# Causal masking in the second layer's attention pass, with the layout of the shared mask constants

A Trainium2 kernel in Tile, reviewed for correctness before it was run.

## The reference

~~~python
import numpy as np
import jax
import jax.numpy as jnp
def _softmax(x, axis=-1):
    return jax.nn.softmax(x, axis=axis)
def _gelu(x):
    return jax.nn.gelu(x, approximate=True)
def _silu(x):
    return jax.nn.silu(x)
def _sigmoid(x):
    return jax.nn.sigmoid(x)
def _layernorm(x, axis=-1, eps=1e-05):
    m = jnp.mean(x, axis=axis, keepdims=True)
    v = jnp.var(x, axis=axis, keepdims=True)
    return (x - m) / jnp.sqrt(v + eps)
def _scatter_add(tgt, idx, src, axis=0):
    return tgt.at[idx].add(src)
def _segment_sum(src, seg, n):
    return jax.ops.segment_sum(src, seg, n)
kernel_name = 'mk_seq_postln_d2_jaxref_r8_f10104'
def setup_inputs(seed: int=0):
    np.random.seed(seed)
    _w = jnp.asarray
    def _L0_attn_setup():
        import jax, jax.numpy as jnp
        import numpy as np
        import math
        H = 16
        KV = 8
        D = 128
        HID = 256
        LAYER_IDX = 1
        LAMBDA_INIT = 0.8 - 0.6 * math.exp(-0.3 * LAYER_IDX)
        EPS = 1e-05
        key = jax.random.key(seed)
        ks = jax.random.split(key, 8)
        B, S = (2, 256)
        op_size = H * D + 2 * KV * D
        return {'hidden_states': jax.random.normal(ks[0], (B, S, HID), jnp.float32), 'Wqkv_w': jax.random.normal(ks[1], (op_size, HID), jnp.float32) * 0.02, 'Wqkv_b': jnp.zeros((op_size,), jnp.float32), 'lambda_q1': jax.random.normal(ks[2], (D,), jnp.float32) * 0.1, 'lambda_k1': jax.random.normal(ks[3], (D,), jnp.float32) * 0.1, 'lambda_q2': jax.random.normal(ks[4], (D,), jnp.float32) * 0.1, 'lambda_k2': jax.random.normal(ks[5], (D,), jnp.float32) * 0.1, 'subln_w': jnp.ones((2 * D,), jnp.float32), 'out_w': jax.random.normal(ks[6], (HID, H * D), jnp.float32) * 0.02, 'out_b': jnp.zeros((HID,), jnp.float32)}
    _L0_attn_in = _L0_attn_setup()
    def _L0_ffn_setup():
        import jax, jax.numpy as jnp
        import numpy as np
        B, S, D, H = (4, 256, 256, 1024)
        def fwht(x):
            orig_shape = x.shape
            n = orig_shape[-1]
            x = x.reshape(-1, n)
            h = 1
            while h < n:
                xb = x.reshape(-1, n // (2 * h), 2, h)
                a = xb[:, :, 0, :]
                b = xb[:, :, 1, :]
                x = jnp.stack([a + b, a - b], axis=2).reshape(-1, n)
                h *= 2
            scale = jnp.asarray(1.0 / np.sqrt(n), dtype=x.dtype)
            return (x * scale).reshape(orig_shape)
        key = jax.random.key(seed)
        kx, k1, k2, k3 = jax.random.split(key, 4)
        x = jax.random.normal(kx, (B, S, D), dtype=jnp.float32)
        W1 = jax.random.normal(k1, (H, D), dtype=jnp.float32) * (1.0 / np.sqrt(D))
        W2 = jax.random.normal(k2, (D, H), dtype=jnp.float32) * (1.0 / np.sqrt(H))
        W3 = jax.random.normal(k3, (H, D), dtype=jnp.float32) * (1.0 / np.sqrt(D))
        return {'x': x, 'W1': W1, 'W2': W2, 'W3': W3}
    _L0_ffn_in = _L0_ffn_setup()
    def _L1_attn_setup():
        import math
        import jax, jax.numpy as jnp
        import numpy as np
        NUM_HEAD = 16
        EMB = 256
        HEAD_DIM = EMB // NUM_HEAD
        B, T = (2, 256)
        def get_slopes(n):
            start = 2 ** (-2 ** (-(math.log2(n) - 3)))
            return np.array([start * start ** i for i in range(n)], dtype=np.float32)
        key = jax.random.key(seed)
        ks = jax.random.split(key, 5)
        x = jax.random.normal(ks[0], (B, T, EMB), jnp.float32)
        def w(k, scale=0.02):
            return jax.random.normal(k, (EMB, EMB), jnp.float32) * scale
        return {'x': x, 'Wq': w(ks[1]), 'bq': jnp.zeros((EMB,), jnp.float32), 'Wk': w(ks[2]), 'bk': jnp.zeros((EMB,), jnp.float32), 'Wv': w(ks[3]), 'bv': jnp.zeros((EMB,), jnp.float32), 'Wo': w(ks[4], scale=0.02 / math.sqrt(24)), 'bo': jnp.zeros((EMB,), jnp.float32)}
    _L1_attn_in = _L1_attn_setup()
    def _L1_ffn_setup():
        import jax, jax.numpy as jnp
        import numpy as np
        B, S, D = (2, 256, 256)
        E = 8
        TOPK = 2
        H_SHARED = 1024
        H_ROUTED = 128
        STD = 0.02
        key = jax.random.key(seed)
        ks = jax.random.split(key, 7)
        return {'x': jax.random.normal(ks[0], (B, S, D), jnp.float32), 'w12': jax.random.normal(ks[1], (E, 2 * H_ROUTED, D), jnp.float32) * STD, 'w3': jax.random.normal(ks[2], (E, D, H_ROUTED), jnp.float32) * STD, 'router_w': jax.random.normal(ks[3], (E, D), jnp.float32) * STD, 'expert_bias': jnp.zeros((E,), jnp.float32), 'sw1': jax.random.normal(ks[4], (H_SHARED, D), jnp.float32) * STD, 'sw2': jax.random.normal(ks[5], (H_SHARED, D), jnp.float32) * STD, 'sw3': jax.random.normal(ks[6], (D, H_SHARED), jnp.float32) * STD}
    _L1_ffn_in = _L1_ffn_setup()
    _d = {'L0_attn_hidden_states': _L0_attn_in['hidden_states'], 'L0_attn_Wqkv_w': _L0_attn_in['Wqkv_w'], 'L0_attn_Wqkv_b': _L0_attn_in['Wqkv_b'], 'L0_attn_lambda_q1': _L0_attn_in['lambda_q1'], 'L0_attn_lambda_k1': _L0_attn_in['lambda_k1'], 'L0_attn_lambda_q2': _L0_attn_in['lambda_q2'], 'L0_attn_lambda_k2': _L0_attn_in['lambda_k2'], 'L0_attn_subln_w': _L0_attn_in['subln_w'], 'L0_attn_out_w': _L0_attn_in['out_w'], 'L0_attn_out_b': _L0_attn_in['out_b'], 'L0_ffn_W1': _L0_ffn_in['W1'], 'L0_ffn_W2': _L0_ffn_in['W2'], 'L0_ffn_W3': _L0_ffn_in['W3'], 'L1_attn_Wq': _L1_attn_in['Wq'], 'L1_attn_bq': _L1_attn_in['bq'], 'L1_attn_Wk': _L1_attn_in['Wk'], 'L1_attn_bk': _L1_attn_in['bk'], 'L1_attn_Wv': _L1_attn_in['Wv'], 'L1_attn_bv': _L1_attn_in['bv'], 'L1_attn_Wo': _L1_attn_in['Wo'], 'L1_attn_bo': _L1_attn_in['bo'], 'L1_ffn_w12': _L1_ffn_in['w12'], 'L1_ffn_w3': _L1_ffn_in['w3'], 'L1_ffn_router_w': _L1_ffn_in['router_w'], 'L1_ffn_expert_bias': _L1_ffn_in['expert_bias'], 'L1_ffn_sw1': _L1_ffn_in['sw1'], 'L1_ffn_sw2': _L1_ffn_in['sw2'], 'L1_ffn_sw3': _L1_ffn_in['sw3']}
    _x0 = _d['L0_attn_hidden_states']
    _d['L0_attn_hidden_states'] = jax.random.normal(jax.random.fold_in(jax.random.key(seed), 1), (2, 1024, 256), dtype=_x0.dtype)
    del _x0
    return _d
def reference(L0_attn_hidden_states, L0_attn_Wqkv_w, L0_attn_Wqkv_b, L0_attn_lambda_q1, L0_attn_lambda_k1, L0_attn_lambda_q2, L0_attn_lambda_k2, L0_attn_subln_w, L0_attn_out_w, L0_attn_out_b, L0_ffn_W1, L0_ffn_W2, L0_ffn_W3, L1_attn_Wq, L1_attn_bq, L1_attn_Wk, L1_attn_bk, L1_attn_Wv, L1_attn_bv, L1_attn_Wo, L1_attn_bo, L1_ffn_w12, L1_ffn_w3, L1_ffn_router_w, L1_ffn_expert_bias, L1_ffn_sw1, L1_ffn_sw2, L1_ffn_sw3):
    def _L0_attn_ref(hidden_states, Wqkv_w, Wqkv_b, lambda_q1, lambda_k1, lambda_q2, lambda_k2, subln_w, out_w, out_b):
        import jax, jax.numpy as jnp
        import numpy as np
        import math
        H = 16
        KV = 8
        D = 128
        HID = 256
        LAYER_IDX = 1
        LAMBDA_INIT = 0.8 - 0.6 * math.exp(-0.3 * LAYER_IDX)
        EPS = 1e-05
        B, S, _ = hidden_states.shape
        qkv = hidden_states @ Wqkv_w.T + Wqkv_b
        q, k, v = jnp.split(qkv, [H * D, H * D + KV * D], axis=-1)
        q = q.reshape(B, S, H // 2, 2, D)
        k = k.reshape(B, S, KV // 2, 2, D)
        v = v.reshape(B, S, KV // 2, 2 * D)
        rep = H // KV
        k = jnp.repeat(k, rep, axis=2)
        v = jnp.repeat(v, rep, axis=2)
        scale = D ** (-0.5)
        causal = jnp.tril(jnp.ones((S, S), bool))
        neg = jnp.finfo(jnp.float32).min
        def attn_map(qi, ki):
            s = jnp.einsum('bqhd,bkhd->bhqk', qi, ki) * scale
            s = jnp.where(causal, s, neg)
            return jax.nn.softmax(s, axis=-1)
        p1 = attn_map(q[:, :, :, 0], k[:, :, :, 0])
        p2 = attn_map(q[:, :, :, 1], k[:, :, :, 1])
        lam1 = jnp.exp(jnp.sum(lambda_q1 * lambda_k1))
        lam2 = jnp.exp(jnp.sum(lambda_q2 * lambda_k2))
        lam = lam1 - lam2 + LAMBDA_INIT
        p = p1 - lam * p2
        o = jnp.einsum('bhqk,bkhe->bqhe', p, v)
        rms = jax.lax.rsqrt(jnp.mean(o * o, axis=-1, keepdims=True) + EPS)
        o = o * rms * subln_w
        o = o * (1.0 - LAMBDA_INIT)
        o = o.reshape(B, S, H * D)
        return o @ out_w.T + out_b
    def _L0_ffn_ref(x, W1, W2, W3):
        import jax, jax.numpy as jnp
        import numpy as np
        B, S, D, H = (4, 256, 256, 1024)
        def fwht(x):
            orig_shape = x.shape
            n = orig_shape[-1]
            x = x.reshape(-1, n)
            h = 1
            while h < n:
                xb = x.reshape(-1, n // (2 * h), 2, h)
                a = xb[:, :, 0, :]
                b = xb[:, :, 1, :]
                x = jnp.stack([a + b, a - b], axis=2).reshape(-1, n)
                h *= 2
            scale = jnp.asarray(1.0 / np.sqrt(n), dtype=x.dtype)
            return (x * scale).reshape(orig_shape)
        up_gate = jnp.einsum('bsd,hd->bsh', x, W1)
        up_lin = jnp.einsum('bsd,hd->bsh', x, W3)
        hidden = jax.nn.silu(up_gate) * up_lin
        hidden = fwht(hidden)
        out = jnp.einsum('bsh,dh->bsd', hidden, W2)
        return out
    def _L1_attn_ref(x, Wq, bq, Wk, bk, Wv, bv, Wo, bo):
        import math
        import jax, jax.numpy as jnp
        import numpy as np
        NUM_HEAD = 16
        EMB = 256
        HEAD_DIM = EMB // NUM_HEAD
        B, T = (2, 256)
        def get_slopes(n):
            start = 2 ** (-2 ** (-(math.log2(n) - 3)))
            return np.array([start * start ** i for i in range(n)], dtype=np.float32)
        Bx, Tx, C = x.shape
        slopes = jnp.asarray(get_slopes(NUM_HEAD))
        def split_heads(y):
            return y.reshape(Bx, Tx, NUM_HEAD, HEAD_DIM).transpose(0, 2, 1, 3)
        q = split_heads(x @ Wq + bq)
        k = split_heads(x @ Wk + bk)
        v = split_heads(x @ Wv + bv)
        attn = jnp.einsum('bhqd,bhkd->bhqk', q, k) / jnp.sqrt(jnp.float32(HEAD_DIM))
        alibi = -slopes[:, None, None] * (Tx - 1 - jnp.arange(Tx, dtype=jnp.float32))[None, None, :]
        attn = attn + alibi
        causal = jnp.tril(jnp.ones((Tx, Tx), dtype=bool))[None, None]
        attn = jnp.where(causal, attn, jnp.finfo(jnp.float32).min)
        p = jax.nn.softmax(attn, axis=-1)
        out = jnp.einsum('bhqk,bhkd->bhqd', p, v).transpose(0, 2, 1, 3).reshape(Bx, Tx, C)
        return out @ Wo + bo
    def _L1_ffn_ref(x, w12, w3, router_w, expert_bias, sw1, sw2, sw3):
        import jax, jax.numpy as jnp
        import numpy as np
        B, S, D = (2, 256, 256)
        E = 8
        TOPK = 2
        H_SHARED = 1024
        H_ROUTED = 128
        STD = 0.02
        b, s, d = x.shape
        g = x @ sw1.T
        u = x @ sw2.T
        shared_out = jax.nn.silu(g) * u @ sw3.T
        scores = jax.nn.sigmoid(x @ router_w.T)
        selection_scores = scores + expert_bias
        _, top_idx = jax.lax.top_k(selection_scores, TOPK)
        top_scores = jnp.take_along_axis(scores, top_idx, axis=-1)
        top_scores = top_scores / (top_scores.sum(-1, keepdims=True) + 1e-09)
        flat_x = x.reshape(-1, d)
        T = flat_x.shape[0]
        flat_idx = top_idx.reshape(T, TOPK)
        flat_sc = top_scores.reshape(T, TOPK)
        combine = jnp.zeros((T, E), x.dtype).at[jnp.arange(T)[:, None], flat_idx].add(flat_sc)
        h12 = jnp.einsum('td,ehd->teh', flat_x, w12)
        h1, h2 = jnp.split(h12, 2, axis=-1)
        h = jax.nn.silu(h1) * h2
        out_e = jnp.einsum('teh,edh->ted', h, w3)
        routed_out = jnp.einsum('ted,te->td', out_e, combine).reshape(b, s, d)
        return shared_out + routed_out
    x = L0_attn_hidden_states
    x = _layernorm(x + _L0_attn_ref(x, L0_attn_Wqkv_w, L0_attn_Wqkv_b, L0_attn_lambda_q1, L0_attn_lambda_k1, L0_attn_lambda_q2, L0_attn_lambda_k2, L0_attn_subln_w, L0_attn_out_w, L0_attn_out_b), axis=-1)
    x = _layernorm(x + _L0_ffn_ref(x, L0_ffn_W1, L0_ffn_W2, L0_ffn_W3), axis=-1)
    x = _layernorm(x + _L1_attn_ref(x, L1_attn_Wq, L1_attn_bq, L1_attn_Wk, L1_attn_bk, L1_attn_Wv, L1_attn_bv, L1_attn_Wo, L1_attn_bo), axis=-1)
    x = _layernorm(x + _L1_ffn_ref(x, L1_ffn_w12, L1_ffn_w3, L1_ffn_router_w, L1_ffn_expert_bias, L1_ffn_sw1, L1_ffn_sw2, L1_ffn_sw3), axis=-1)
    return x
_drawn_inputs = setup_inputs
def setup_inputs(seed=0):
    import zlib
    import numpy as np
    out = dict(_drawn_inputs(seed))
    spreads = {'L0_attn_Wqkv_b': (0.0, 0.1),
     'L0_attn_subln_w': (1.0, 0.2),
     'L0_attn_out_b': (0.0, 0.1),
     'L1_attn_bq': (0.0, 0.8),
     'L1_attn_bk': (0.0, 2.0),
     'L1_attn_bv': (0.0, 0.8),
     'L1_attn_bo': (0.0, 0.1),
     'L1_ffn_expert_bias': (0.0, 0.8)}
    factors = {'L0_attn_lambda_q1': 4.586,
     'L0_attn_lambda_k1': 8.0,
     'L0_attn_lambda_q2': 200.0,
     'L0_attn_lambda_k2': 3.009,
     'L1_attn_Wq': 8.0,
     'L1_attn_Wk': 8.0,
     'L1_attn_Wv': 5.286,
     'L1_attn_Wo': 4.31,
     'L1_ffn_w12': 6.304,
     'L1_ffn_w3': 5.985,
     'L1_ffn_router_w': 8.0,
     'L1_ffn_sw1': 5.053,
     'L1_ffn_sw2': 4.94,
     'L1_ffn_sw3': 4.939}
    for name, (base, spread) in spreads.items():
        noise = np.random.default_rng([zlib.crc32(name.encode()), seed]).standard_normal(out[name].shape)
        drawn = base * np.exp(spread * noise) if base else spread * noise
        out[name] = jnp.asarray(drawn.astype(out[name].dtype))
    for name, factor in factors.items():
        out[name] = (out[name] * factor).astype(out[name].dtype)
    return out
~~~

## The kernel before

This version produced NaN or inf:

~~~text
NonfiniteError: dt.float32@sk_8451_set:[[1024, 128], [1, 1024]]_acted has 8 nonfinite elements, 0.006103515625%
~~~

~~~python
import math
from collections import deque
from contextlib import ExitStack
import concourse.bass as bass
import concourse.tile as tile
from concourse import mybir
from concourse.masks import make_identity
from concourse._compat import with_exitstack
F32 = mybir.dt.float32
F32R = mybir.dt.float32r
AF = mybir.ActivationFunctionType
ALU = mybir.AluOpType
AX = mybir.AxisListType
PSUM = bass.MemoryType.PSUM
P = 128
B, S, D = 2, 1024, 256
NT = B * S
NCH = NT // P
NB = NT // 512
CB = S // P
EPS = 1e-5
NEG = -1.0e30
G = 4
HD = 128
LAMBDA_INIT = 0.8 - 0.6 * math.exp(-0.3 * 1)
QSCALE = HD ** -0.5
FF = 1024
NF = FF // P
NH, DH = 16, 16
NTL = 4
RP = DH + 1
RS = 4 * RP
RM = RS + 2
E = 8
@with_exitstack
def block_kernel(ctx: ExitStack, tc: tile.TileContext, t: dict, out: bass.AP):
    nc = tc.nc
    const = ctx.enter_context(tc.tile_pool(name="const", bufs=1))
    xpool = ctx.enter_context(tc.tile_pool(name="xpool", bufs=1))
    xtp = ctx.enter_context(tc.tile_pool(name="xtp", bufs=4))
    small = ctx.enter_context(tc.tile_pool(name="small", bufs=4))
    wf = ctx.enter_context(tc.tile_pool(name="wf", bufs=1))
    ps = ctx.enter_context(tc.tile_pool(name="ps", bufs=2, space=PSUM))
    def ps_wide(name):
        return ps.tile([P, 2, 512], F32, tag="s", name=name, bufs=2)
    def ps_bank(name):
        return ps.tile([P, 512], F32, tag="m", name=name, bufs=4)
    xs = []
    for c in range(NCH):
        xc = xpool.tile([P, D], F32, tag=f"x{c}", name=f"x{c}")
        nc.sync.dma_start(out=xc, in_=t["x"][c * P : (c + 1) * P, :])
        xs.append(xc)
    ident = const.tile([P, P], F32, tag="ident", name="ident")
    make_identity(nc, ident)
    mask_qk = const.tile([P, 2, P], F32, tag="mask_qk", name="mask_qk")
    nc.gpsimd.memset(mask_qk, 0.0)
    nc.gpsimd.affine_select(
        out=mask_qk, in_=mask_qk, compare_op=ALU.is_ge, fill=NEG, base=0,
        pattern=[[0, 2], [-1, P]], channel_multiplier=1,
    )
    mask_kq = const.tile([P, 2, P], F32, tag="mask_kq", name="mask_kq")
    nc.gpsimd.memset(mask_kq, 0.0)
    nc.gpsimd.affine_select(
        out=mask_kq, in_=mask_kq, compare_op=ALU.is_ge, fill=NEG, base=0,
        pattern=[[0, 2], [1, P]], channel_multiplier=-1,
    )
    neg_half = const.tile([P, 2], F32, tag="neg_half", name="neg_half")
    nc.gpsimd.memset(neg_half, -0.5)
    def load(pool, shape, src, name, tag=None, bufs=None):
        w = pool.tile(shape, F32, tag=tag or name, name=name, bufs=bufs)
        nc.sync.dma_start(out=w, in_=src)
        return w
    def rsqrt(dst, src, scale, n):
        nc.gpsimd.tensor_scalar(dst, src, scale, EPS, ALU.mult, ALU.add)
        nc.gpsimd.tensor_tensor(dst, dst, neg_half[:, :n], ALU.pow)
    def layernorm(xc, dst=None):
        st = small.tile([P, 6], F32, tag="ln_st", name="ln_st")
        nc.vector.bn_stats(st, xc)
        mv = small.tile([P, 2], F32, tag="ln_mv", name="ln_mv")
        nc.vector.bn_aggr(mv, st)
        rs = small.tile([P, 1], F32, tag="ln_rs", name="ln_rs")
        rsqrt(rs, mv[:, 1:2], 1.0, 1)
        nc.vector.tensor_scalar(
            xc if dst is None else dst, xc, mv[:, 0:1], rs, ALU.subtract, ALU.mult
        )
    def transposed(blk):
        xt = xtp.tile([P, 2, 512], F32, tag="xt", name=f"xt{blk}")
        for kc in range(2):
            pt = ps_bank("pxt")
            for c in range(4):
                nc.tensor.transpose(
                    pt[:, c * P : (c + 1) * P],
                    xs[blk * 4 + c][:, kc * P : (kc + 1) * P],
                    ident,
                )
            if kc == 0:
                nc.scalar.copy(xt[:, kc, :], pt)
            else:
                nc.vector.tensor_copy(xt[:, kc, :], pt)
        return xt
    def project(dst, w, cols, xt):
        for kc in range(2):
            nc.tensor.matmul(
                dst, lhsT=w[:, kc, cols], rhs=xt[:, kc, :], start=kc == 0, stop=kc == 1
            )
    l0 = ExitStack()
    wgp = l0.enter_context(tc.tile_pool(name="wgp", bufs=2))
    l0c = l0.enter_context(tc.tile_pool(name="l0c", bufs=1))
    qkv = l0.enter_context(tc.tile_pool(name="qkv", bufs=2))
    wk = l0.enter_context(tc.tile_pool(name="wk", bufs=2))
    def load_group(g):
        return load(wgp, [P, 2, 1024], t["wqkv"][g], f"wg{g}", tag="wg")
    wg_next = load_group(0)
    bqk = load(l0c, [P, 24], t["bqk"], "bqk")
    bv = load(l0c, [P, 1024], t["bv"].partition_broadcast(P), "bv")
    lam4 = load(l0c, [P, 4, HD], t["lam"].partition_broadcast(P), "lam4")
    outw = load(l0c, [P, 16, D], t["outw"].rearrange("(c p) n -> p c n", p=P), "outw")
    sub = load(l0c, [P, 2], t["subln"], "sub")
    outb = load(const, [P, D], t["outb"].partition_broadcast(P), "outb")
    w1 = load(wf, [P, 2, FF], t["w1"].rearrange("(k p) f -> p k f", p=P), "w1", tag="wa")
    w3 = load(wf, [P, 2, FF], t["w3"].rearrange("(k p) f -> p k f", p=P), "w3", tag="wb")
    had = load(l0c, [P, P], t["had"], "had")
    bqs = l0c.tile([P, 16], F32, tag="bqs", name="bqs")
    nc.vector.tensor_scalar(bqs, bqk[:, :16], QSCALE, None, ALU.mult)
    lprod = l0c.tile([P, 2, HD], F32, tag="lprod", name="lprod")
    nc.vector.tensor_tensor(lprod, lam4[:, 0:2, :], lam4[:, 2:4, :], ALU.mult)
    lsum = l0c.tile([P, 2], F32, tag="lsum", name="lsum")
    nc.vector.tensor_reduce(lsum, lprod, AX.X, ALU.add)
    lexp = l0c.tile([P, 2], F32, tag="lexp", name="lexp")
    nc.scalar.activation(lexp, lsum, AF.Exp)
    neglam = l0c.tile([P, 1], F32, tag="neglam", name="neglam")
    nc.vector.scalar_tensor_tensor(
        neglam, lexp[:, 1:2], LAMBDA_INIT, lexp[:, 0:1], ALU.subtract, ALU.subtract
    )
    outw_v = outw.rearrange("p (h e) n -> p h e n", e=2)
    for e in range(2):
        nc.gpsimd.tensor_scalar(
            outw_v[:, :, e, :], outw_v[:, :, e, :], sub[:, e : e + 1],
            1.0 - LAMBDA_INIT, ALU.mult, ALU.mult,
        )
    xts = [transposed(blk) for blk in range(NB)]
    for c in range(NCH):
        nc.gpsimd.tensor_tensor(xs[c], xs[c], outb, ALU.add)
    def hadamard_w2():
        raw = qkv.tile([P, NF, D], F32, tag="q", name="w2raw", bufs=3)
        nc.sync.dma_start(out=raw, in_=t["w2"].rearrange("(c p) n -> p c n", p=P))
        tmp = qkv.tile([P, NF, D], F32, tag="q", name="w2tmp", bufs=3)
        dst = wf.tile([P, NF, D], F32, tag="wc", name="w2h")
        for f2 in range(NF // 2):
            pw = ps_bank("pw2")
            for i in range(2):
                nc.tensor.matmul(
                    pw[:, i * D : (i + 1) * D], lhsT=had, rhs=raw[:, 2 * f2 + i, :],
                    start=True, stop=True,
                )
            nc.scalar.copy(
                tmp[:, 2 * f2 : 2 * f2 + 2, :].rearrange("p c n -> p (c n)"), pw
            )
        src, to = tmp, dst
        for h in (1, 2, 4):
            sv = src.rearrange("p (a two h) n -> p a two (h n)", two=2, h=h)
            tv = to.rearrange("p (a two h) n -> p a two (h n)", two=2, h=h)
            nc.gpsimd.tensor_tensor(tv[:, :, 0], sv[:, :, 0], sv[:, :, 1], ALU.add)
            nc.gpsimd.tensor_tensor(tv[:, :, 1], sv[:, :, 0], sv[:, :, 1], ALU.subtract)
            src, to = to, src
        return dst
    def l0_project(g, b, wg):
        qs = []
        for hh in range(2):
            q = qkv.tile([P, 2, S], F32, tag="q", name=f"q{g}{b}{hh}", bufs=3)
            for m in range(2):
                i = 2 * hh + m
                for n in range(2):
                    pq = ps_bank("pq")
                    project(pq, wg, bass.ts(i, P), xts[2 * b + n])
                    nc.scalar.activation(
                        q[:, m, n * 512 : (n + 1) * 512], pq, AF.Identity,
                        bias=bqs[:, 4 * g + i : 4 * g + i + 1], scale=QSCALE,
                    )
            qs.append(q)
        k = qkv.tile([P, 2, S], F32, tag="k", name=f"k{g}{b}")
        for m in range(2):
            for n in range(2):
                pk = ps_bank("pk")
                project(pk, wg, bass.ds(512 + m * P, P), xts[2 * b + n])
                j = 16 + 2 * g + m
                nc.vector.tensor_scalar(
                    k[:, m, n * 512 : (n + 1) * 512], pk, bqk[:, j : j + 1], None, ALU.add
                )
        v = qkv.tile([P, CB, D], F32, tag="v", name=f"v{g}{b}")
        for c in range(CB):
            pv = ps_bank("pv")
            xt = xts[2 * b + c // 4]
            for kc in range(2):
                nc.tensor.matmul(
                    pv[:, :D], lhsT=xt[:, kc, bass.ts(c % 4, P)],
                    rhs=wg[:, kc, 768:1024], start=kc == 0, stop=kc == 1,
                )
            nc.vector.tensor_tensor(
                v[:, c, :], pv[:, :D], bv[:, g * D : (g + 1) * D], ALU.add
            )
        return qs, k, v
    def l0_scores(q, k, qi, hh, r1):
        w = (qi + 1) * P
        es = []
        ssum = small.tile([P, 2], F32, tag="ssum", name="ssum")
        for m in range(2):
            sc = ps_wide("sc")
            scf = sc.rearrange("p a n -> p (a n)")
            for k0 in range(0, w, 512):
                k1 = min(k0 + 512, w)
                nc.tensor.matmul(
                    scf[:, k0:k1], lhsT=q[:, m, bass.ts(qi, P)], rhs=k[:, m, k0:k1],
                    start=True, stop=True,
                )
            nc.vector.tensor_tensor(
                scf[:, w - P : w], scf[:, w - P : w], mask_qk[:, 0, :], ALU.add
            )
            nm = small.tile([P, 1], F32, tag="nm", name="nm")
            nc.vector.tensor_reduce(nm, scf[:, :w], AX.X, ALU.max, negate=True)
            e = wk.tile([P, S], F32, tag=f"e{m}", name=f"e{m}")
            nc.scalar.activation(
                e[:, :w], scf[:, :w], AF.Exp, bias=nm, accum_out=ssum[:, m : m + 1]
            )
            es.append(e)
        rr = small.tile([P, 2], F32, tag="rr", name="rr")
        nc.vector.reciprocal(rr, ssum)
        cf = small.tile([P, 1], F32, tag="cf", name="cf")
        nc.vector.tensor_scalar(
            cf, ssum[:, 0:1], neglam, rr[:, 1:2], ALU.mult, ALU.mult
        )
        nc.vector.tensor_copy(r1[:, hh : hh + 1], rr[:, 0:1])
        nc.vector.scalar_tensor_tensor(
            es[0][:, :w], es[1][:, :w], cf, es[0][:, :w], ALU.mult, ALU.add
        )
        return es[0]
    def l0_values(p, v, qi, hh, po):
        pT = wk.tile([P, S], F32, tag="pT", name="pT")
        for k0 in range(0, qi + 1, 4):
            n = min(4, qi + 1 - k0)
            pt = ps_bank("ppt")
            for i in range(n):
                nc.tensor.transpose(pt[:, bass.ts(i, P)], p[:, bass.ts(k0 + i, P)], ident)
            if k0 == 0:
                nc.scalar.copy(pT[:, : n * P], pt[:, : n * P])
            else:
                nc.vector.tensor_copy(pT[:, k0 * P : (k0 + n) * P], pt[:, : n * P])
        for kc in range(qi + 1):
            nc.tensor.matmul(
                po[:, hh * D : (hh + 1) * D], lhsT=pT[:, bass.ts(kc, P)], rhs=v[:, kc, :],
                start=kc == 0, stop=kc == qi,
            )
    def l0_out(g, c, po, r1):
        ss = small.tile([P, 2], F32, tag="ss", name="ss")
        sq = wk.tile([P, D], F32, tag="sq", name="sq")
        for hh in range(2):
            nc.scalar.activation(
                sq, po[:, hh * D : (hh + 1) * D], AF.Square,
                scale=r1[:, hh : hh + 1], accum_out=ss[:, hh : hh + 1],
            )
        rs = small.tile([P, 2], F32, tag="rs", name="rs")
        rsqrt(rs, ss, 1.0 / D, 2)
        nc.gpsimd.tensor_tensor(rs, rs, r1, ALU.mult)
        on = wk.tile([P, 4, P], F32, tag="on", name="on")
        for hh in range(2):
            nc.vector.tensor_scalar(
                on[:, 2 * hh : 2 * hh + 2, :].rearrange("p c n -> p (c n)"),
                po[:, hh * D : (hh + 1) * D], rs[:, hh : hh + 1], None, ALU.mult,
            )
        pt = ps_bank("pot")
        for i in range(4):
            nc.tensor.transpose(pt[:, bass.ts(i, P)], on[:, i, :], ident)
        oT = wk.tile([P, 4, P], F32, tag="oT", name="oT")
        nc.scalar.copy(oT.rearrange("p c n -> p (c n)"), pt)
        py = ps_bank("py")
        for i in range(4):
            nc.tensor.matmul(
                py[:, :D], lhsT=oT[:, i, :], rhs=outw[:, 4 * g + i, :],
                start=i == 0, stop=i == 3,
            )
        nc.vector.tensor_tensor(xs[c], xs[c], py[:, :D], ALU.add)
        if g == G - 1:
            layernorm(xs[c])
    values, outs = deque(), deque()
    w2h = None
    for g in range(G):
        wg = wg_next
        if g + 1 < G:
            wg_next = load_group(g + 1)
        for b in range(B):
            if g == 1 and b == 0:
                w2h = hadamard_w2()
            qs, k, v = l0_project(g, b, wg)
            for qi in range(CB):
                r1 = small.tile([P, 2], F32, tag="r1", name="r1")
                hold = {}
                for hh in range(2):
                    p = l0_scores(qs[hh], k, qi, hh, r1)
                    if values:
                        values.popleft()()
                    if outs and hh == 1:
                        outs.popleft()()
                    def step(p=p, v=v, qi=qi, hh=hh, hold=hold, g=g, b=b, r1=r1):
                        if hh == 0:
                            hold["po"] = ps_bank("po")
                        l0_values(p, v, qi, hh, hold["po"])
                        if hh == 1:
                            outs.append(lambda: l0_out(g, b * CB + qi, hold["po"], r1))
                    values.append(step)
    while values:
        values.popleft()()
    while outs:
        outs.popleft()()
    l0.close()
    wl = ctx.enter_context(tc.tile_pool(name="wl", bufs=1))
    wq = load(wl, [P, 2, 512], t["wq"].rearrange("(k p) f -> p k f", p=P), "wq")
    wkk = load(wl, [P, 2, 512], t["wk"].rearrange("(k p) f -> p k f", p=P), "wkk")
    wv = load(wl, [P, 2, D], t["wv"].rearrange("(k p) f -> p k f", p=P), "wv")
    wo = load(wl, [P, 2, D], t["wo"].rearrange("(k p) f -> p k f", p=P), "wo")
    bq1 = load(wl, [P, NTL], t["bq1"], "bq1")
    bk1 = load(wl, [P, NTL], t["bk1"], "bk1")
    slope = load(wl, [P, NTL], t["slope"], "slope")
    bv1 = load(wl, [P, D], t["bv1"].partition_broadcast(P), "bv1")
    bo1 = load(wl, [P, D], t["bo1"].partition_broadcast(P), "bo1")
    wr = load(wl, [P, 2, E], t["wr"].rearrange("(k p) e -> p k e", p=P), "wr")
    be = load(wl, [P, E], t["be"].partition_broadcast(P), "be")
    def gated(hp, wp, tag, n, wa, cols_a, wb, cols_b, xt):
        hT = hp.tile([P, n, 512], F32, tag=tag, name=tag)
        for f in range(n):
            pg = ps_wide("pg")
            project(pg[:, 0, :], wa, cols_a(f), xt)
            project(pg[:, 1, :], wb, cols_b(f), xt)
            sg = wp.tile([P, 512], F32, tag="sg", name="sg")
            nc.scalar.activation(sg, pg[:, 0, :], AF.Sigmoid)
            nc.vector.tensor_tensor(sg, sg, pg[:, 0, :], ALU.mult)
            nc.vector.tensor_tensor(hT[:, f, :], sg, pg[:, 1, :], ALU.mult)
        return hT
    with tc.tile_pool(name="h0p", bufs=2) as hp, tc.tile_pool(name="f0p", bufs=3) as wp:
        def f0_down(blk, hT):
            for c in range(4):
                po = ps_bank("pd")
                for f in range(NF):
                    nc.tensor.matmul(
                        po[:, :D], lhsT=hT[:, f, bass.ts(c, P)], rhs=w2h[:, f, :],
                        start=f == 0, stop=f == NF - 1,
                    )
                xc = xs[4 * blk + c]
                nc.vector.tensor_tensor(xc, xc, po[:, :D], ALU.add)
                layernorm(xc)
        prev = None
        for blk in range(NB):
            xt = transposed(blk)
            hT = gated(
                hp, wp, "h", NF, w1, lambda f: bass.ts(f, P), w3, lambda f: bass.ts(f, P), xt
            )
            if prev is not None:
                f0_down(*prev)
            prev = (blk, hT)
        f0_down(*prev)
    sw1 = load(wf, [P, 2, FF], t["sw1"].rearrange("(k p) f -> p k f", p=P), "sw1", tag="wa")
    sw2 = load(wf, [P, 2, FF], t["sw2"].rearrange("(k p) f -> p k f", p=P), "sw2", tag="wb")
    sw3 = load(wf, [P, NF, D], t["sw3"].rearrange("(c p) n -> p c n", p=P), "sw3", tag="wc")
    with ExitStack() as l1:
        l1c = l1.enter_context(tc.tile_pool(name="l1c", bufs=1))
        qk1 = l1.enter_context(tc.tile_pool(name="qk1", bufs=2))
        w1p = l1.enter_context(tc.tile_pool(name="w1p", bufs=2))
        pos = l1c.tile([P, S], F32, tag="pos", name="pos")
        nc.gpsimd.iota(
            pos, pattern=[[1, S]], base=-(S - 1), channel_multiplier=0,
            allow_small_or_imprecise_dtypes=True,
        )
        identr = l1c.tile([P, P], F32R, tag="identr", name="identr")
        nc.vector.tensor_copy(identr, ident)
        maskr = l1c.tile([P, P], F32R, tag="maskr", name="maskr")
        nc.vector.tensor_copy(maskr, mask_qk[:, 0, :])
        va = l1c.tile([P, CB, NH, 32], F32, tag="va", name="va")
        nc.gpsimd.memset(va, 0.0)
        nc.gpsimd.memset(va[:, :, :, DH : DH + 1], 1.0)
        stacks = []
        for i in range(2):
            qs_ = l1c.tile([P, 4, S], F32R, tag=f"qs{i}", name=f"qs{i}")
            ks_ = l1c.tile([P, 4, S], F32R, tag=f"ks{i}", name=f"ks{i}")
            nc.gpsimd.memset(ks_[64:96, :, :].bitcast(F32), 1.0)
            stacks.append((qs_, ks_))
        def stack(dst, f, order):
            hi = w1p.tile([P, S], F32R, tag="hi", name="hi", bufs=1)
            nc.scalar.copy(hi, f)
            nc.gpsimd.tensor_tensor(f.bitcast(F32R), f, hi.bitcast(F32), ALU.subtract)
            for j in range(4):
                for i, part in enumerate(order):
                    src = (hi.bitcast(F32), f)[part]
                    nc.sync.dma_start(
                        out=dst[i * RP : (i + 1) * RP, j, :].bitcast(F32),
                        in_=src[32 * j : 32 * j + RP, :],
                    )
        def l1_project(b, tl, xt2, qst, kst):
            q = qk1.tile([P, S], F32, tag="f1", name=f"q1_{b}{tl}")
            k = qk1.tile([P, S], F32, tag="f1", name=f"k1_{b}{tl}")
            nc.gpsimd.tensor_scalar(
                k, pos, slope[:, tl : tl + 1], bk1[:, tl : tl + 1], ALU.mult, ALU.add
            )
            for n in range(2):
                cols = slice(n * 512, (n + 1) * 512)
                pq = ps_bank("pq1")
                project(pq, wq, bass.ts(tl, P), xt2[n])
                nc.vector.tensor_scalar(
                    q[:, cols], pq, bq1[:, tl : tl + 1], DH ** -0.5, ALU.add, ALU.mult
                )
                pk = ps_bank("pk1")
                project(pk, wkk, bass.ts(tl, P), xt2[n])
                nc.vector.tensor_tensor(k[:, cols], k[:, cols], pk, ALU.add)
            stack(qst, q, (0, 0, 1, 1))
            stack(kst, k, (0, 1, 0, 1))
        def l1_maxima(qst, kst):
            mx = small.tile([P, CB, 4], F32, tag="mx", name="mx", bufs=2)
            mp = small.tile([P, CB, 4, 2], F32, tag="mp", name="mp", bufs=2)
            for half in range(2):
                for qi in range(4 * half, 4 * half + 4):
                    w = (qi + 1) * P
                    for jp in range(2):
                        dst = mx[:, qi, 2 * jp : 2 * jp + 2]
                        parts = []
                        for k0 in range(0, w, 512):
                            k1 = min(k0 + 512, w)
                            sc = ps_wide("sm")
                            for jj in range(2):
                                j = 2 * jp + jj
                                nc.tensor.matmul(
                                    sc[:, jj, : k1 - k0],
                                    lhsT=qst[:RS, j, bass.ts(qi, P)],
                                    rhs=kst[:RS, j, k0:k1], start=True, stop=k1 < w,
                                )
                                if k1 == w:
                                    nc.tensor.matmul(
                                        sc[:, jj, k1 - k0 - P : k1 - k0],
                                        lhsT=identr, rhs=maskr, start=False, stop=True,
                                    )
                            if w <= 512:
                                to = dst
                            else:
                                to = small.tile([P, 2], F32, tag=f"mx{k0}", name="mxp")
                                parts.append(to)
                            nc.vector.tensor_reduce(
                                to.unsqueeze(2), sc[:, :, : k1 - k0], AX.X, ALU.max,
                                negate=True,
                            )
                        if w > 512:
                            nc.vector.tensor_tensor(dst, parts[-2], parts[-1], ALU.min)
                h4 = slice(4 * half, 4 * half + 4)
                nc.vector.tensor_copy(mp[:, h4, :, 0].bitcast(F32R), mx[:, h4, :])
                nc.vector.tensor_tensor(
                    mp[:, h4, :, 1], mx[:, h4, :], mp[:, h4, :, 0], ALU.subtract
                )
                pm = ps_bank("pm")
                for i in range(4):
                    nc.tensor.transpose(
                        pm[:8, bass.ts(i, P)],
                        mp[:, 4 * half + i, :, :].rearrange("p j e -> p (j e)"), ident,
                    )
                mT = w1p.tile([8, 512], F32, tag="mT", name="mT")
                nc.scalar.copy(mT, pm[:8, :])
                for j in range(4):
                    nc.sync.dma_start(
                        out=qst[RS:RM, j, half * 512 : (half + 1) * 512].bitcast(F32),
                        in_=mT[2 * j : 2 * j + 2, :],
                    )
        def l1_attend(tl, qst, kst, osb):
            for qb in range(2):
                po = ps_bank("po1")
                nk = 4 * qb + 4
                late = deque()
                for kc in range(nk):
                    q0 = max(kc * P, qb * 512)
                    w = (qb + 1) * 512 - q0
                    pes = []
                    for jp in range(2):
                        sc = ps_wide("sk")
                        for jj in range(2):
                            j = 2 * jp + jj
                            nc.tensor.matmul(
                                sc[:, jj, :w], lhsT=kst[:RM, j, bass.ts(kc, P)],
                                rhs=qst[:RM, j, q0 : q0 + w], start=True, stop=True,
                            )
                        pe = w1p.tile([P, 2, 512], F32, tag="pe", name="pe", bufs=4)
                        nc.scalar.activation(pe[:, :, :w], sc[:, :, :w], AF.Exp)
                        if kc >= 4 * qb:
                            nc.gpsimd.affine_select(
                                out=pe[:, :, :P], in_=pe[:, :, :P], compare_op=ALU.is_ge,
                                fill=0.0, base=0, pattern=[[0, 2], [1, P]],
                                channel_multiplier=-1,
                            )
                        pes.append(pe)
                    def av(pes=pes, kc=kc, w=w):
                        for j in range(4):
                            nc.tensor.matmul(
                                po[32 * j : 32 * j + 32, 512 - w :],
                                lhsT=va[:, kc, 4 * tl + j, :], rhs=pes[j // 2][:, j % 2, :w],
                                start=kc == 0, stop=kc == nk - 1,
                            )
                    late.append(av)
                    if len(late) > 1:
                        late.popleft()()
                while late:
                    late.popleft()()
                oT = w1p.tile([P, 512], F32, tag="oT1", name="oT1", bufs=1)
                nc.scalar.copy(oT, po)
                pt = ps_bank("pt1")
                for i in range(4):
                    nc.tensor.transpose(pt[:, bass.ts(i, P)], oT[:, bass.ts(i, P)], ident)
                pv = pt.rearrange("p (a e) -> p a e", e=32)
                rd = small.tile([P, 16, 1], F32, tag="rd", name="rd")
                nc.vector.reciprocal(rd, pv[:, :, DH : DH + 1])
                for i in range(4):
                    nc.vector.tensor_tensor(
                        osb[:, 4 * qb + i, tl * 64 : tl * 64 + 64].rearrange(
                            "p (j e) -> p j e", e=DH
                        ),
                        pv[:, 4 * i : 4 * i + 4, :DH],
                        rd[:, 4 * i : 4 * i + 4, :].to_broadcast([P, 4, DH]),
                        ALU.mult,
                    )
        def l1_out(c, osb, i):
            pt = ps_bank("pto")
            for kc in range(2):
                nc.tensor.transpose(pt[:, bass.ts(kc, P)], osb[:, i, bass.ts(kc, P)], ident)
            aT = w1p.tile([P, 2, P], F32, tag="aT", name="aT", bufs=1)
            nc.scalar.copy(aT.rearrange("p c n -> p (c n)"), pt[:, :D])
            py = ps_bank("py1")
            for kc in range(2):
                nc.tensor.matmul(
                    py[:, :D], lhsT=aT[:, kc, :], rhs=wo[:, kc, :], start=kc == 0, stop=kc == 1
                )
            nc.vector.tensor_tensor(xs[c], xs[c], py[:, :D], ALU.add)
            layernorm(xs[c])
        for b in range(B):
            xt2 = [transposed(2 * b + n) for n in range(2)]
            for c in range(CB):
                nc.gpsimd.tensor_tensor(xs[b * CB + c], xs[b * CB + c], bo1, ALU.add)
            for c in range(CB):
                pv = ps_bank("pv1")
                for kc in range(2):
                    nc.tensor.matmul(
                        pv[:, :D], lhsT=xt2[c // 4][:, kc, bass.ts(c % 4, P)],
                        rhs=wv[:, kc, :], start=kc == 0, stop=kc == 1,
                    )
                nc.vector.tensor_tensor(
                    va[:, c, :, :DH],
                    pv[:, :D].rearrange("p (h e) -> p h e", e=DH),
                    bv1.rearrange("p (h e) -> p h e", e=DH),
                    ALU.add,
                )
            osb = w1p.tile([P, CB, D], F32, tag="osb", name="osb", bufs=1)
            prev = None
            for tl in range(NTL):
                qst, kst = stacks[tl % 2]
                l1_project(b, tl, xt2, qst, kst)
                l1_maxima(qst, kst)
                if prev is not None:
                    l1_attend(*prev, osb)
                prev = (tl, qst, kst)
            l1_attend(*prev, osb)
            for c in range(CB):
                l1_out(b * CB + c, osb, c)
    with tc.tile_pool(name="h1p", bufs=2) as hp, tc.tile_pool(name="f1p", bufs=3) as wp:
        w12 = load(wp, [P, 2, E * D], t["w12"].rearrange("(k p) f -> p k f", p=P), "w12", bufs=1)
        we3 = load(wp, [P, E, D], t["we3"].rearrange("(e p) n -> p e n", p=P), "we3", bufs=1)
        rank = wp.tile([P, 4, E], F32, tag="rank", name="rank", bufs=1)
        nc.gpsimd.iota(
            rank, pattern=[[0, 4], [-1, E]], base=E, channel_multiplier=0,
            allow_small_or_imprecise_dtypes=True,
        )
        def route(xt):
            def tl(name, n=E):
                return small.tile([P, 4, n], F32, tag="rt_" + name, name="rt_" + name, bufs=2)
            def wide(a):
                return a.to_broadcast([P, 4, E])
            pr = ps_bank("pr")
            prv = pr[:, : 4 * E].rearrange("p (c e) -> p c e", e=E)
            for c in range(4):
                for kc in range(2):
                    nc.tensor.matmul(
                        prv[:, c, :], lhsT=xt[:, kc, bass.ts(c, P)], rhs=wr[:, kc, :],
                        start=kc == 0, stop=kc == 1,
                    )
            sc = tl("sc")
            nc.scalar.activation(sc, prv, AF.Sigmoid)
            sel = tl("sel")
            nc.vector.tensor_tensor(
                sel, sc, be.unsqueeze(1).to_broadcast([P, 4, E]), ALU.add
            )
            picked = []
            for i in range(2):
                mx = tl(f"mx{i}", 1)
                nc.vector.tensor_reduce(mx, sel, AX.X, ALU.max)
                cand = tl(f"cand{i}")
                nc.vector.tensor_tensor(cand, sel, wide(mx), ALU.is_equal)
                nc.vector.tensor_tensor(cand, cand, rank, ALU.mult)
                first = tl(f"first{i}", 1)
                nc.vector.tensor_reduce(first, cand, AX.X, ALU.max)
                oh = tl(f"oh{i}")
                nc.vector.tensor_tensor(oh, cand, wide(first), ALU.is_equal)
                picked.append(oh)
                if i == 0:
                    nc.vector.scalar_tensor_tensor(
                        sel, oh, -3.0e38, sel, ALU.mult, ALU.add
                    )
            comb = tl("comb")
            nc.vector.tensor_tensor(comb, picked[0], picked[1], ALU.add)
            nc.vector.tensor_tensor(comb, comb, sc, ALU.mult)
            tot = tl("tot", 1)
            nc.vector.tensor_reduce(tot, comb, AX.X, ALU.add)
            nc.vector.tensor_scalar(tot, tot, 1e-9, None, ALU.add)
            nc.vector.reciprocal(tot, tot)
            nc.vector.tensor_tensor(comb, comb, wide(tot), ALU.mult)
            return comb
        def f1_down(blk, hS, hR, comb):
            for c in range(4):
                xc = xs[4 * blk + c]
                po = ps_bank("pd1")
                for f in range(NF):
                    nc.tensor.matmul(
                        po[:, :D], lhsT=hS[:, f, bass.ts(c, P)], rhs=sw3[:, f, :],
                        start=f == 0, stop=f == NF - 1,
                    )
                nc.vector.tensor_tensor(xc, xc, po[:, :D], ALU.add)
                for e2 in range(E // 2):
                    pe = ps_bank("pe1")
                    for i in range(2):
                        nc.tensor.matmul(
                            pe[:, i * D : (i + 1) * D],
                            lhsT=hR[:, 2 * e2 + i, bass.ts(c, P)], rhs=we3[:, 2 * e2 + i, :],
                            start=True, stop=True,
                        )
                    for i in range(2):
                        e = 2 * e2 + i
                        nc.vector.scalar_tensor_tensor(
                            xc, pe[:, i * D : (i + 1) * D], comb[:, c, e : e + 1], xc,
                            ALU.mult, ALU.add,
                        )
                y = wp.tile([P, D], F32, tag="y", name="y")
                layernorm(xc, y)
                c0 = (4 * blk + c) * P
                nc.sync.dma_start(out=out[c0 : c0 + P, :], in_=y)
        prev = None
        for blk in range(NB):
            xt = transposed(blk)
            comb = route(xt)
            hS = gated(
                hp, wp, "hs", NF, sw1, lambda f: bass.ts(f, P), sw2, lambda f: bass.ts(f, P), xt
            )
            hR = gated(
                hp, wp, "hr", E, w12, lambda f: bass.ds(f * D, P),
                w12, lambda f: bass.ds(f * D + P, P), xt,
            )
            if prev is not None:
                f1_down(*prev)
            prev = (blk, hS, hR, comb)
        f1_down(*prev)
def _arrays(i):
    import numpy as np
    a = {k: np.asarray(v) for k, v in i.items()}
    f = np.float32
    w = a["L0_attn_Wqkv_w"]
    groups = []
    for g in range(G):
        rows = np.concatenate(
            [
                w[g * 512 : (g + 1) * 512],
                w[2048 + g * 256 : 2048 + (g + 1) * 256],
                w[3072 + g * 256 : 3072 + (g + 1) * 256],
            ]
        )
        groups.append(rows.T.reshape(2, P, 1024).transpose(1, 0, 2))
    bias = a["L0_attn_Wqkv_b"]
    had = np.ones((1, 1), f)
    while had.shape[0] < P:
        had = np.block([[had, had], [had, -had]]).astype(f)
    had = had * f(1.0 / np.sqrt(FF))
    def padded(m):
        p = np.zeros((D, NH, 32), f)
        p[:, :, :DH] = m.reshape(D, NH, DH)
        return p.reshape(D, NH * 32)
    def rows(v, at=None, value=0.0):
        p = np.zeros((NTL, 4, 32), f)
        p[:, :, :DH] = v.reshape(NTL, 4, DH)
        if at is not None:
            p[:, :, at] = value
        return p.reshape(NTL, P).T
    start = 2 ** (-(2 ** (-(math.log2(NH) - 3))))
    slopes = np.array([start * start**h for h in range(NH)], dtype=f)
    slope = np.zeros((NTL, 4, 32), f)
    slope[:, :, DH] = slopes.reshape(NTL, 4)
    d = {
        "x": a["L0_attn_hidden_states"].reshape(NT, D),
        "wqkv": np.stack(groups),
        "bqk": bias[:3072].reshape(24, P).T,
        "bv": bias[3072:],
        "lam": np.stack(
            [a["L0_attn_lambda_" + n] for n in ("q1", "q2", "k1", "k2")]
        ),
        "outw": a["L0_attn_out_w"].T,
        "outb": a["L0_attn_out_b"],
        "subln": a["L0_attn_subln_w"].reshape(2, P).T,
        "w1": a["L0_ffn_W1"].T,
        "w3": a["L0_ffn_W3"].T,
        "w2": a["L0_ffn_W2"].T,
        "had": had,
        "wq": padded(a["L1_attn_Wq"]),
        "wk": padded(a["L1_attn_Wk"]),
        "wv": a["L1_attn_Wv"],
        "wo": a["L1_attn_Wo"],
        "bq1": rows(a["L1_attn_bq"], DH, DH**0.5),
        "bk1": rows(a["L1_attn_bk"]),
        "slope": slope.reshape(NTL, P).T,
        "bv1": a["L1_attn_bv"],
        "bo1": a["L1_attn_bo"],
        "w12": a["L1_ffn_w12"].reshape(E * D, D).T,
        "we3": a["L1_ffn_w3"].transpose(0, 2, 1).reshape(E * P, D),
        "wr": a["L1_ffn_router_w"].T,
        "be": a["L1_ffn_expert_bias"],
        "sw1": a["L1_ffn_sw1"].T,
        "sw2": a["L1_ffn_sw2"].T,
        "sw3": a["L1_ffn_sw3"].T,
    }
    return {k: np.ascontiguousarray(v) for k, v in d.items()}
def kernel(**inputs):
    import concourse.bacc as _bacc
    import concourse.tile as _tile
    from concourse.bass_utils import run_bass_kernel_spmd as _run
    nc = _bacc.Bacc("TRN2", target_bir_lowering=False, num_devices=1)
    arrays, args = {}, {}
    for name, a in _arrays(inputs).items():
        arrays[f"in_{name}_dram"] = a
        args[name] = nc.dram_tensor(
            f"in_{name}_dram", a.shape, mybir.dt.from_np(a.dtype), kind="ExternalInput"
        ).ap()
    out = nc.dram_tensor("out_dram", (NT, D), F32, kind="ExternalOutput").ap()
    with _tile.TileContext(nc) as tc:
        block_kernel(tc, args, out)
    r = _run(nc, [arrays], core_ids=[0])
    return r.results[0]["out_dram"].reshape(B, S, D)
~~~

## The change

The second layer's attention computes transposed scores and exponentiates them on ScalarE. The change applies the causal mask to the scores before the exponential. On each diagonal block a second matmul adds a key-by-query mask through an identity, in the same accumulation group as the scores, so the exponential yields exact zeros above the diagonal and the later `affine_select` on GpSimd goes away. The two mask constants shrink to one `[P, P]` block each, and `maskr` holds both orientations in F32R.

~~~diff
--- before.py
+++ after.py
@@ -51,19 +51,19 @@
         nc.sync.dma_start(out=xc, in_=t["x"][c * P : (c + 1) * P, :])
         xs.append(xc)
     ident = const.tile([P, P], F32, tag="ident", name="ident")
     make_identity(nc, ident)
-    mask_qk = const.tile([P, 2, P], F32, tag="mask_qk", name="mask_qk")
+    mask_qk = const.tile([P, P], F32, tag="mask_qk", name="mask_qk")
     nc.gpsimd.memset(mask_qk, 0.0)
     nc.gpsimd.affine_select(
         out=mask_qk, in_=mask_qk, compare_op=ALU.is_ge, fill=NEG, base=0,
-        pattern=[[0, 2], [-1, P]], channel_multiplier=1,
+        pattern=[[-1, P]], channel_multiplier=1,
     )
-    mask_kq = const.tile([P, 2, P], F32, tag="mask_kq", name="mask_kq")
+    mask_kq = const.tile([P, P], F32, tag="mask_kq", name="mask_kq")
     nc.gpsimd.memset(mask_kq, 0.0)
     nc.gpsimd.affine_select(
         out=mask_kq, in_=mask_kq, compare_op=ALU.is_ge, fill=NEG, base=0,
-        pattern=[[0, 2], [1, P]], channel_multiplier=-1,
+        pattern=[[1, P]], channel_multiplier=-1,
     )
     neg_half = const.tile([P, 2], F32, tag="neg_half", name="neg_half")
     nc.gpsimd.memset(neg_half, -0.5)
     def load(pool, shape, src, name, tag=None, bufs=None):
@@ -213,9 +213,9 @@
                     scf[:, k0:k1], lhsT=q[:, m, bass.ts(qi, P)], rhs=k[:, m, k0:k1],
                     start=True, stop=True,
                 )
             nc.vector.tensor_tensor(
-                scf[:, w - P : w], scf[:, w - P : w], mask_qk[:, 0, :], ALU.add
+                scf[:, w - P : w], scf[:, w - P : w], mask_qk, ALU.add
             )
             nm = small.tile([P, 1], F32, tag="nm", name="nm")
             nc.vector.tensor_reduce(nm, scf[:, :w], AX.X, ALU.max, negate=True)
             e = wk.tile([P, S], F32, tag=f"e{m}", name=f"e{m}")
@@ -370,10 +370,11 @@
             allow_small_or_imprecise_dtypes=True,
         )
         identr = l1c.tile([P, P], F32R, tag="identr", name="identr")
         nc.vector.tensor_copy(identr, ident)
-        maskr = l1c.tile([P, P], F32R, tag="maskr", name="maskr")
-        nc.vector.tensor_copy(maskr, mask_qk[:, 0, :])
+        maskr = l1c.tile([P, 2, P], F32R, tag="maskr", name="maskr")
+        nc.vector.tensor_copy(maskr[:, 0, :], mask_qk)
+        nc.vector.tensor_copy(maskr[:, 1, :], mask_kq)
         va = l1c.tile([P, CB, NH, 32], F32, tag="va", name="va")
         nc.gpsimd.memset(va, 0.0)
         nc.gpsimd.memset(va[:, :, :, DH : DH + 1], 1.0)
         stacks = []
@@ -432,9 +433,9 @@
                                 )
                                 if k1 == w:
                                     nc.tensor.matmul(
                                         sc[:, jj, k1 - k0 - P : k1 - k0],
-                                        lhsT=identr, rhs=maskr, start=False, stop=True,
+                                        lhsT=identr, rhs=maskr[:, 0, :], start=False, stop=True,
                                     )
                             if w <= 512:
                                 to = dst
                             else:
@@ -478,18 +479,18 @@
                         for jj in range(2):
                             j = 2 * jp + jj
                             nc.tensor.matmul(
                                 sc[:, jj, :w], lhsT=kst[:RM, j, bass.ts(kc, P)],
-                                rhs=qst[:RM, j, q0 : q0 + w], start=True, stop=True,
+                                rhs=qst[:RM, j, q0 : q0 + w], start=True,
+                                stop=kc < 4 * qb,
                             )
+                            if kc >= 4 * qb:
+                                nc.tensor.matmul(
+                                    sc[:, jj, :P], lhsT=identr, rhs=maskr[:, 1, :],
+                                    start=False, stop=True,
+                                )
                         pe = w1p.tile([P, 2, 512], F32, tag="pe", name="pe", bufs=4)
                         nc.scalar.activation(pe[:, :, :w], sc[:, :, :w], AF.Exp)
-                        if kc >= 4 * qb:
-                            nc.gpsimd.affine_select(
-                                out=pe[:, :, :P], in_=pe[:, :, :P], compare_op=ALU.is_ge,
-                                fill=0.0, base=0, pattern=[[0, 2], [1, P]],
-                                channel_multiplier=-1,
-                            )
                         pes.append(pe)
                     def av(pes=pes, kc=kc, w=w):
                         for j in range(4):
                             nc.tensor.matmul(
~~~

## The check

The check is the build for the chip, then a run in the instruction-level simulator with its race detector on. The run must end, and the outputs must be finite and agree with the reference within bounds. The ways it can end:

A. it passes
B. a data race: two accesses to the same memory (SBUF, PSUM or DRAM) that nothing orders, a PSUM bank conflict among them
C. a semaphore race: a wait that different increments can meet, or an increment or clear that is not ordered with a wait and can change what the wait sees
D. deadlock or hang: instructions wait on each other for ever, whether the build finds the cycle, the simulator stops, or the run times out
E. NaN or inf turns up in an output or on the way
F. wrong values: finite, but they differ from the reference by more than the check allows
G. a read of memory that was never written or still holds another tile's data, or an access out of bounds
H. the build refuses the kernel: no space, an operand or instruction that the hardware rules do not allow, or a check of the builder such as low-precision accumulation
I. the chip stops the program with an error

## The review, before the run

**Cause of the earlier non-finite values.** ALiBi favours later keys. The steepest slope is 2^-0.5 ≈ 0.707, so within a diagonal block an uncausal key can exceed the causal maximum by about 127 × 0.707 ≈ 90 plus the content score. That is past the fp32 exponential limit near 88.7. The old code zeroed those elements only after `AF.Exp`. Eight bad elements out of 128 × 1024 fits a few corner elements.

**Mask geometry.** For `kc >= 4 * qb`, `q0 = max(kc * P, qb * 512)` equals `kc * P`, so the diagonal block is the first P columns, which is where `sc[:, jj, :P]` points. Partitions are keys and columns are queries. `pattern=[[1, P]], channel_multiplier=-1` keeps q − k ≥ 0, as needed. `identr` is symmetric, so the product is `mask_kq` itself. Blocks with `kc < 4 * qb`, and columns past P, are wholly causal. No uncausal score reaches Exp.

**Mask numerics.** 0 × −1e30 is zero and score − 1e30 stays finite. L0 already exponentiates such values. Each row keeps its diagonal key, and its maximum is subtracted through rows 68–69, so the sum in column `DH` is near or above 1 and `reciprocal(rd, ...)` is safe.

**PSUM accumulation.** `sc` is `[P, 2, 512]`, one bank per `jj`. The score matmul has `start=True`; the mask matmul has `start=False` over columns just written. By the Trainium skill's "PSUM — Partial Sum Buffer", a start clears one bank over the written quadrants, so `jj=1` cannot disturb `jj=0`. `stop=kc < 4 * qb` leaves the group to be closed by the mask matmul. `l1_maxima` already uses this form, including a stop over only P columns followed by a wider read, and it must have run before the earlier failure.

**The `po` accumulation.** Four groups share one bank at `po[32 * j : 32 * j + 32, ...]`, one quadrant each. At `kc == 0`, w is 512 for both `qb`, so every column is started. Later writes `512 - w :` add where bits are set. All 128 × 512 elements are written before `oT` copies them.

**Slots.** `pe` has 4 buffers, two per `kc`. `late` delays `av` by one trip, so slots 0–1 are released by the already emitted `av(0)` before `kc = 2` needs them. "s" takes 2 × 2 banks and "m" takes 4, eight in all. Removing the GpSimd write leaves ScalarE as the only writer of `pe`, and `[:w]` is both written and read.

**Shapes and space.** `mask_qk` and `mask_kq` save 512 bytes each per partition; `maskr` adds 512. The L0 use `mask_qk` has the right `[P, P]` shape. Both slices of `maskr` are written before any matmul.

**Stacks.** The four 17-row parts fill rows 0–67. Rows 68–69 of `ks_` keep 1.0, and those of `qst` receive high and low parts of −max. `stacks[tl % 2]` is rewritten only after the older attend is emitted.

**Code past the earlier stopping point.**
- Transposed index `a = 4 * i + j` matches the slices of `pv` and `rd`.
- `va` is fully initialised: zeros, ones at `DH`, then values.
- `bo1` is added after `transposed`, as the residual needs.
- Router ranks run 8 to 1, so ties go to the lower expert. `-3.0e38` stays finite. `comb` uses scores, not biased scores.
- `w12` columns `f * D` and `f * D + P` match the h1/h2 split, and `we3` matches its transpose.
- `rt_comb` with 2 buffers covers the one-block delay of `f1_down`.

**L0 algebra.** `neglam` equals −lam, `cf` scales by ssum0/ssum1, and `r1` undoes it before the RMS. The Hadamard product ends in `dst` after three swaps.

**Least trusted place.** The least trusted place is final accuracy after L1: split F32R scores with ALiBi terms up to 723, sharp softmax, and a top-2 choice that could flip on a near tie. Score error is about 1e-4, similar to fp32 itself, and router gaps are normally far larger.

Chances: A 0.87, B 0.02, C 0.01, D 0.01, E 0.02, F 0.04, G 0.01, H 0.02, I 0.00.

Forecast: A

## The result

The version passed the check.

## Why

**What the two runs decide.** The earlier version stopped with "has 8 nonfinite elements" on an `sk` tile; this version passed. The diff moves the causal mask of `l1_attend` from `pe`, after `AF.Exp`, to `sc`, before it. The other edits give the masks one `[P, P]` block each and `maskr` two slots, and adapt the places that read them. Masking before the exponential therefore cured the failure.

**Why the old order overflowed.** The steepest slope is 2^-0.5 ≈ 0.707. In a diagonal block an uncausal key lies up to 127 positions after its query, so ALiBi alone adds about 89.8 above the query's own position. The fp32 exponential overflows near 88.7. The subtracted maximum covers causal keys only, so nothing bounded those elements. The next slope is 0.5 and gives at most 63.5, which suits a count as low as eight. The printed width 1024 is 2 × 512, the shape of a trip with `w` of 512.

**Columns and orientation.** For `kc >= 4 * qb`, `q0` equals `kc * P`, so the diagonal block is `sc[:, jj, :P]`. Masking the last P columns, as `k1 - k0 - P : k1 - k0` does in `l1_maxima`, would be right here only when `w` is 128. Here partitions are keys and columns are queries, so `maskr[:, 1, :]`, copied from `mask_kq`, is needed. With `maskr[:, 0, :]` the allowed triangle would be removed and the dangerous one kept.

**Accumulation.** The score matmul has `start=True` and the mask matmul `start=False`. The Trainium skill's "PSUM — Partial Sum Buffer" states that a matmul without the first flag adds where the written bit is set, and that the first flag clears bits in one bank only. The scores have just set those bits, and each `jj` has its own bank. On the chip, with `start=True` on the mask, the diagonal block would hold the mask alone: every allowed score would become 0 and its exponential 1, finite and wrong. `l1_maxima` uses the same identity-and-mask form, and its result feeds the rows that `l1_attend` reads, so that form had run before the old failure.

**Finite mask.** `NEG = -1.0e30` matters because the mask passes through an identity matmul. The products 0 × −1e30 vanish; with minus infinity, 0 × inf would give NaN. Layer 0 already exponentiated scores near −1e30 in the earlier run.

**Order of mask and exponential.** The mask matmul is written before `nc.scalar.activation(pe[:, :, :w], sc[:, :, :w], AF.Exp)`, and Tile orders the read of `sc` after both writes. Issued after it, the mask would have left the overflow in place.

**Slots.** `pe` has four buffers and uses two per `kc`. `late.popleft()()` emits `av` for `kc` 0 at the end of `kc` 1, before `kc` 2 needs its slots. Popping only at `len(late) > 2` would have put the slot request of `kc` 2 ahead of that release in code order (not run).

**Not settled.** No run shows where the eight elements lay, so the corner account rests on arithmetic. The error margin at the output is not shown. The slips above were not run.

## On a chip

The pass leaves open how the F32R products of split scores and mask, and the table-based exponential on scores near −1e30, come out on silicon. The Trainium skill's "ScalarE: Activation LUTs" gives a measured exponential error of up to 165 ULP on [1,2); nothing shown says whether the simulator models it, or how F32R rounds on the chip.

## The review in hindsight

The forecast was right. The deciding step was to work out the overflow first, "127 × 0.707 ≈ 90", and then to check that the mask reaches exactly the elements that could overflow: "the diagonal block is the first P columns", with keys on partitions. Together these close the overflow of the earlier version. The accumulation was then tied to `l1_maxima`, a form that had already run.

One weak spot is the numerics line. "Score error is about 1e-4, similar to fp32 itself, and router gaps are normally far larger" is given without a calculation. The fp32 spacing near 723, about 6e-5, is in line with its first part; nothing printed supports the part about router gaps. The pass agrees with it but does not measure it. The review did name accuracy as the place of least trust and gave F the largest chance after A, which was fair.

The finite mask was treated briefly: "0 × −1e30 is zero" is the point that makes an identity matmul safe as a mask.

## What to carry to other kernels

When a causal mask is applied after an exponential, bound the masked elements too: a maximum taken over allowed keys does not limit the others, and a position bias can push them past the fp32 range. When the mask moves into an accumulating matmul, check four things: the orientation of the block, its columns on every trip, `start=False` onto columns just written in the same bank, and a finite fill value.
